# A change to a kernel

A Trainium2 kernel in Tile for eight cores. Each change is traced through the code before it is run; then its result is given, and at the end why.

## The inputs

From the reference program:

~~~python
kernel_name = 'mk_macaron_d1_jaxref_r8_bac1ad'
~~~

The reference program's inputs, by name, type and shape, before any split over the cores:

~~~text
L0_attn_x: bfloat16 [8, 256, 128]
L0_attn_norm_w: bfloat16 [128]
L0_attn_Wq: bfloat16 [128, 128]
L0_attn_bq: bfloat16 [128]
L0_attn_Wk: bfloat16 [128, 128]
L0_attn_bk: bfloat16 [128]
L0_attn_Wv: bfloat16 [128, 128]
L0_attn_bv: bfloat16 [128]
L0_attn_Wo: bfloat16 [128, 128]
L0_attn_bo: bfloat16 [128]
L0_ffn_w_gate: bfloat16 [128, 8]
L0_ffn_b_gate: bfloat16 [8]
L0_ffn_W1: bfloat16 [8, 128, 512]
L0_ffn_b1: bfloat16 [8, 512]
L0_ffn_W2: bfloat16 [8, 512, 128]
L0_ffn_b2: bfloat16 [8, 128]
~~~

## The kernel

This version passes the check below.

~~~python
import math
from contextlib import ExitStack
from concourse import mybir
FP32 = mybir.dt.float32
BF16 = mybir.dt.bfloat16
ALU = mybir.AluOpType
ACT = mybir.ActivationFunctionType
AX = mybir.AxisListType
E = 8
H = 16
CHUNKS = ((0, 1), (1, 2), (2, 4), (4, 6), (6, 8))
def input_shard_spec():
    return {"L0_attn_x": (("core_a", "core_b", "hbm"), None, None)}
def kernel(tc, ins, outs):
    nc = tc.nc
    out = outs[0]
    x_in = ins["L0_attn_x"]
    es = ExitStack()
    with es:
        const = es.enter_context(tc.sbuf_pool(name="const", bufs=1))
        work = es.enter_context(tc.sbuf_pool(name="work", bufs=1))
        hpool = es.enter_context(tc.sbuf_pool(name="hp", bufs=6))
        psA = es.enter_context(tc.psum_pool(name="psA", bufs=4))
        psB = es.enter_context(tc.psum_pool(name="psB", bufs=3))
        psC = es.enter_context(tc.psum_pool(name="psC", bufs=1))
        def A(name, shape=(128, 512), dt=FP32):
            return psA.tile(list(shape), dt, name=name, tag="A")
        def B(name, shape=(128, 128), dt=FP32):
            return psB.tile(list(shape), dt, name=name, tag="B")
        x0 = const.tile([128, 2, 128], BF16, name="x0")
        W1 = const.tile([128, E, 512], BF16, name="W1")
        Wl = const.tile([128, E, 512], BF16, name="Wl")
        W2 = const.tile([128, E, 4, 128], BF16, name="W2")
        wg = const.tile([128, E], BF16, name="wg")
        bgb = const.tile([128, E], BF16, name="bgb")
        b2r = const.tile([E, 128], BF16, name="b2r")
        wqkvo = const.tile([128, 4, 128], BF16, name="wqkvo")
        brow = const.tile([5, 128], BF16, name="brow")
        nwb = const.tile([128, 128], BF16, name="nwb")
        def row(nm):
            return ins[nm][:].rearrange("(o e) -> o e", o=1)
        w1d, w2d = ins["L0_ffn_W1"], ins["L0_ffn_W2"]
        nc.sync.dma_start(out=x0[:], in_=x_in[0].rearrange("(t p) d -> p t d", p=128))
        nc.scalar.dma_start(out=W1[127:128, :, :], in_=ins["L0_ffn_b1"][:, :].unsqueeze(0))
        nc.scalar.dma_start(out=wg[:], in_=ins["L0_ffn_w_gate"][:, :])
        for a, b in CHUNKS:
            nc.sync.dma_start(out=W1[0:127, a:b, :], in_=w1d[a:b, 0:127, :].rearrange("e d m -> d e m"))
            nc.scalar.dma_start(out=Wl[0:127, a:b, :], in_=w1d[a:b, 127, :].unsqueeze(0).to_broadcast([127, b - a, 512]))
            nc.sync.dma_start(out=W2[:, a:b], in_=w2d[a:b].rearrange("e (p t) d -> p e t d", t=4))
        for j, nm in enumerate(("Wq", "Wk", "Wv", "Wo")):
            nc.sync.dma_start(out=wqkvo[:, j, :], in_=ins["L0_attn_" + nm][:, :])
        identf = const.tile([128, 128], FP32, name="identf")
        nc.gpsimd.memset(identf[:], 0.0)
        nc.gpsimd.affine_select(out=identf[:], in_=identf[:], compare_op=ALU.not_equal, fill=1.0, base=0,
                                pattern=[[-1, 128]], channel_multiplier=1)
        mhalf = const.tile([128, 1], FP32, name="mhalf")
        nc.vector.memset(mhalf[:], -0.5)
        xTs = {}
        for k in ("a0", "a1", "b0", "b1"):
            xTs[k] = const.tile([128, 128], BF16, name="xT" + k)
            nc.vector.memset(xTs[k][:], 1.0)
        ident = const.tile([128, 128], BF16, name="ident")
        nc.vector.tensor_copy(ident[:], identf[:])
        wg32 = const.tile([128, E], FP32, name="wg32")
        nc.vector.tensor_copy(wg32[:], wg[:])
        nc.gpsimd.dma_start(out=bgb[:], in_=row("L0_ffn_b_gate").to_broadcast([128, E]))
        def rsqrt(var, eps, nm):
            v = work.tile([128, 1], FP32, name="v" + nm)
            r = work.tile([128, 1], FP32, name="r" + nm)
            nc.vector.tensor_scalar(v[:], var, eps[0], eps[1], ALU.mult, ALU.add)
            nc.gpsimd.tensor_tensor(r[:], v[:], mhalf[:], ALU.pow)
            return r
        def layer_stats(x, eps, nm):
            st = work.tile([128, 6], FP32, name="st" + nm)
            mv = work.tile([128, 2], FP32, name="mv" + nm)
            nc.vector.bn_stats(out=st[:], in_=x)
            nc.vector.bn_aggr(out=mv[:], in_=st[:])
            return mv, rsqrt(mv[:, 1:2], eps, nm)
        late = {}
        def ffn(x, dst, f, t):
            nm = "%s%d" % (f, t)
            mv, rs = layer_stats(x, (1.0, 1e-5), nm)
            xn = work.tile([128, 128], FP32, name="xn" + nm)
            nc.vector.tensor_scalar(xn[:], x, mv[:, 0:1], rs[:], ALU.subtract, ALU.mult)
            pt = B("pt" + nm)
            nc.tensor.transpose(pt[:], xn[:], identf[:])
            xT = xTs[nm]
            nc.vector.tensor_copy(xT[0:127, :], pt[0:127, :])
            xT32 = work.tile([128, 128], FP32, name="xT32" + nm)
            nc.scalar.copy(xT32[:], pt[:])
            yield
            hs = {}
            acc = work.tile([128, 128], FP32, name="acc" + nm)
            def up(e):
                ph = A("ph%d" % e + nm, (128, 4, 128))
                for mt in range(4):
                    nc.tensor.matmul(ph[:, mt, :], W1[:, e, mt::4], xT[:], start=True, stop=True)
                hs[e] = hpool.tile([128, 4, 128], BF16, name="h%d" % e + nm, tag="h%d" % t)
                nc.scalar.activation(hs[e][:], ph[:], ACT.Relu)
            up(0)
            yield
            pg = B("pg" + nm, (128, E))
            nc.tensor.matmul(pg[:], xT32[:], wg32[:], start=True, stop=True)
            lg = work.tile([128, E], FP32, name="lg" + nm)
            nc.vector.tensor_tensor(lg[:], pg[:], bgb[:], ALU.add)
            mx = work.tile([128, 8], FP32, name="mx" + nm)
            ix = work.tile([128, 8], mybir.dt.uint32, name="ix" + nm)
            nc.vector.max(mx[:], lg[:])
            nmx = work.tile([128, 1], FP32, name="nmx" + nm)
            nc.vector.tensor_scalar(nmx[:], mx[:, 0:1], -1.0, math.log(2.0), ALU.mult, ALU.add)
            se = work.tile([128, 1], FP32, name="se" + nm)
            ex = work.tile([128, E], FP32, name="ex" + nm)
            nc.scalar.activation(ex[:], lg[:], ACT.Exp, bias=nmx[:], accum_out=se[:])
            nc.vector.max_index(ix[:], mx[:], lg[:])
            ixf = work.tile([128, 1], FP32, name="ixf" + nm)
            nc.vector.tensor_copy(ixf[:], ix[:, 0:1])
            hp = work.tile([128, 1], FP32, name="hp" + nm)
            nc.vector.reciprocal(hp[:], se[:])
            w = work.tile([128, E], FP32, name="w" + nm)
            nc.vector.tensor_scalar(w[:], iota8[:], ixf[:], hp[:], ALU.is_equal, ALU.mult)
            up(1)
            yield
            def down(e):
                py = B("py%d" % e + nm)
                for mt in range(4):
                    nc.tensor.matmul(py[:], hs[e][:, mt, :], W2[:, e, mt, :], start=(mt == 0), stop=(mt == 3))
                o = dst if e == E - 1 else acc[:]
                nc.vector.scalar_tensor_tensor(o, py[:], w[:, e:e + 1], x if e == 0 else acc[:], ALU.mult, ALU.add)
            for s in range(2, E + 2):
                if s < E:
                    up(s)
                down(s - 2)
                if s == 4:
                    wb = work.tile([128, E], BF16, name="wb" + nm)
                    nc.vector.tensor_copy(wb[:], w[:])
                    pw = B("pw" + nm, (E, 128), BF16)
                    nc.tensor.transpose(pw[:], wb[:], ident[:])
                    wT = work.tile([E, 128], BF16, name="wT" + nm)
                    nc.vector.tensor_copy(wT[:], pw[:])
                    pc = B("pc" + nm)
                    nc.tensor.matmul(pc[:], wT[:], b2r[:], start=True, stop=True)
                    nc.vector.tensor_tensor(acc[:], pc[:], acc[:], ALU.add)
                yield
        iota8 = const.tile([128, E], FP32, name="iota8")
        x1 = [const.tile([128, 128], FP32, name="x1%d" % t) for t in range(2)]
        x2 = [const.tile([128, 128], FP32, name="x2%d" % t) for t in range(2)]
        mine = [const.tile([128, 128], BF16, name="mine%d" % t) for t in range(2)]
        f0 = ffn(x0[:, 0, :], x1[0][:], "a", 0)
        f1 = ffn(x0[:, 1, :], x1[1][:], "a", 1)
        next(f0)
        next(f1)
        nc.gpsimd.iota(iota8[:], pattern=[[1, E]], base=0, channel_multiplier=0, allow_small_or_imprecise_dtypes=True)
        nc.gpsimd.dma_start(out=b2r[:], in_=ins["L0_ffn_b2"][:, :])
        for j, nm in enumerate(("attn_bq", "attn_bk", "attn_bv", "attn_bo", "attn_norm_w")):
            nc.gpsimd.dma_start(out=brow[j:j + 1, :], in_=row("L0_" + nm))
        nc.gpsimd.dma_start(out=nwb[:], in_=row("L0_attn_norm_w").to_broadcast([128, 128]))
        keep = const.tile([128, 128], BF16, name="keep")
        nc.gpsimd.memset(keep[:], 1.0)
        nc.gpsimd.affine_select(out=keep[:], in_=keep[:], compare_op=ALU.is_ge, fill=0.0, base=0,
                                pattern=[[1, 128]], channel_multiplier=-1)
        va = [const.tile([128, H, 9], BF16, name="va%d" % t) for t in range(2)]
        for t in range(2):
            nc.gpsimd.memset(va[t][:], 1.0)
        fix = iter(CHUNKS)
        def shift():
            c = next(fix, None)
            if c is not None:
                a, b = c
                nc.vector.tensor_tensor(W1[0:127, a:b, :], W1[0:127, a:b, :], Wl[0:127, a:b, :], ALU.subtract)
        shift()
        next(f0)
        shift()
        next(f0)
        next(f1)
        shift()
        next(f0)
        next(f1)
        shift()
        next(f0)
        next(f1)
        shift()
        for _ in range(2):
            next(f0)
            next(f1)
        pw = A("pwT", (128, 4, 128), BF16)
        for j in range(4):
            nc.tensor.transpose(pw[:, j, :], wqkvo[:, j, :], ident[:])
        pbr = B("pbr", (128, 6), BF16)
        nc.tensor.transpose(pbr[:, 0:5], brow[:], ident[0:5, 0:5])
        bcol = const.tile([128, 6], FP32, name="bcol")
        nc.vector.tensor_copy(bcol[:, 0:5], pbr[:, 0:5])
        bcolb = const.tile([128, 6], BF16, name="bcolb")
        nc.vector.tensor_copy(bcolb[:, 0:5], pbr[:, 0:5])
        WT = const.tile([128, 4, 128], BF16, name="WT")
        nc.vector.tensor_scalar(WT[:, 0:3, :], pw[:, 0:3, :], bcol[:, 4:5], None, ALU.mult)
        nc.vector.tensor_copy(WT[:, 3, :], pw[:, 3, :])
        pbo = B("pbo")
        nc.tensor.matmul(pbo[:], bcolb[:, 2:3].to_broadcast([128, 128]), WT[:, 3, :], start=True, stop=False)
        nc.tensor.matmul(pbo[:], bcolb[:, 3:4].to_broadcast([128, 128]), ident[:], start=False, stop=True)
        bob = const.tile([128, 128], FP32, name="bob")
        nc.vector.tensor_copy(bob[:], pbo[:])
        jm = const.tile([128, 4], FP32, name="jm")
        nc.vector.tensor_reduce(jm[:], ident[:].rearrange("p (i j d) -> p j i d", i=4, j=4), AX.XY, ALU.add)
        jmb = const.tile([128, 4, 128], BF16, name="jmb")
        nc.gpsimd.tensor_copy(jmb[:], jm[:].unsqueeze(2).to_broadcast([128, 4, 128]))
        kT = [const.tile([128, 128], BF16, name="kT%d" % t) for t in range(2)]
        qT = [const.tile([128, 128], BF16, name="qT%d" % t) for t in range(2)]
        qz = [const.tile([128, 4, 128], BF16, name="qz%d" % t) for t in range(2)]
        res = [const.tile([128, 128], FP32, name="res%d" % t) for t in range(2)]
        def qkv(t):
            mv, rs = layer_stats(x1[t][:], (1.0 + 1e-6, 1e-11), "m%d" % t)
            xc = work.tile([128, 128], BF16, name="xc%d" % t)
            nc.vector.tensor_scalar(xc[:], x1[t][:], mv[:, 0:1], rs[:], ALU.subtract, ALU.mult)
            pt = B("ptm%d" % t, dt=BF16)
            nc.tensor.transpose(pt[:], xc[:], ident[:])
            xcT = work.tile([128, 128], BF16, name="xcT%d" % t)
            nc.vector.tensor_copy(xcT[:], pt[:])
            pk = B("pk%d" % t, (128, 2, 128))
            nc.tensor.matmul(pk[:, 0, :], WT[:, 0, :], xcT[:], start=True, stop=True)
            nc.tensor.matmul(pk[:, 1, :], WT[:, 1, :], xcT[:], start=True, stop=True)
            pv = B("pv%d" % t)
            nc.tensor.matmul(pv[:], xcT[:], WT[:, 2, :], start=True, stop=True)
            nc.vector.tensor_scalar(qT[t][:], pk[:, 0, :], bcol[:, 0:1], 8.0 ** -0.5, ALU.add, ALU.mult)
            nc.vector.tensor_tensor(qz[t][:], qT[t][:].unsqueeze(1).to_broadcast([128, 4, 128]), jmb[:], ALU.mult)
            nc.scalar.activation(kT[t][:], pk[:, 1, :], ACT.Identity, bias=bcol[:, 1:2])
            nc.scalar.copy(va[t][:, :, 0:8], pv[:].rearrange("p (h d) -> p h d", d=8))
            xa = work.tile([128, 128], FP32, name="xa%d" % t)
            nc.gpsimd.tensor_scalar(xa[:], x1[t][:], mv[:, 0:1], rs[:], ALU.subtract, ALU.mult)
            nc.gpsimd.tensor_tensor(xa[:], xa[:], nwb[:], ALU.mult)
            nc.gpsimd.tensor_tensor(xa[:], xa[:], bob[:], ALU.add)
            nc.gpsimd.tensor_tensor(res[t][:], xa[:], x1[t][:], ALU.add)
        po = {}
        def scores(t, i):
            r = slice(32 * i, 32 * i + 32)
            Ps = []
            for kt in range(t + 1):
                s = A("s%d%d%d" % (t, i, kt), (128, 4, 128))
                nc.tensor.matmul(s[:], kT[kt][r, :], qz[t][r, :, :], start=True, stop=True)
                P = hpool.tile([128, 4, 128], BF16, name="P%d%d%d" % (t, i, kt), tag="P")
                nc.scalar.activation(P[:], s[:], ACT.Exp)
                if kt == t:
                    nc.vector.tensor_tensor(P[:], P[:], keep[:].unsqueeze(1).to_broadcast([128, 4, 128]), ALU.mult)
                Ps.append(P)
            return Ps
        def values(t, i, Ps):
            for j in range(4):
                h = 4 * i + j
                for kt in range(t + 1):
                    nc.tensor.matmul(po[t][:, h, :], Ps[kt][:, j, :], va[kt][:, h, :], start=(kt == 0), stop=(kt == t))
        def post(t):
            rec = work.tile([128, H], FP32, name="rec%d" % t)
            nc.vector.reciprocal(rec[:], po[t][:, :, 8])
            ob = work.tile([128, H, 8], BF16, name="ob%d" % t)
            nc.vector.tensor_tensor(ob[:], po[t][:, :, 0:8], rec[:].unsqueeze(2).to_broadcast([128, H, 8]), ALU.mult)
            pt = B("pto%d" % t, dt=BF16)
            nc.tensor.transpose(pt[:], ob[:].rearrange("p h d -> p (h d)"), ident[:])
            oT = work.tile([128, 128], BF16, name="oT%d" % t)
            nc.vector.tensor_copy(oT[:], pt[:])
            pp = B("pp%d" % t)
            nc.tensor.matmul(pp[:], oT[:], WT[:, 3, :], start=True, stop=True)
            nc.vector.tensor_tensor(x2[t][:], pp[:], res[t][:], ALU.add)
        def attend(t):
            po[t] = psC.tile([128, H, 9], FP32, name="po%d" % t, tag="C")
            prev = None
            for i in range(4):
                Ps = scores(t, i)
                if prev is not None:
                    values(t, i - 1, prev)
                prev = Ps
            values(t, 3, prev)
        for _ in f0:
            next(f1, None)
        qkv(0)
        for _ in f1:
            pass
        attend(0)
        qkv(1)
        post(0)
        attend(1)
        g0 = ffn(x2[0][:], mine[0][:], "b", 0)
        g1 = ffn(x2[1][:], mine[1][:], "b", 1)
        next(g0)
        next(g0)
        next(g0)
        post(1)
        next(g0)
        next(g1)
        for _ in g0:
            pass
        def gather(t):
            every = const.tile([128, 8, 128], BF16, name="every%d" % t)
            with tc.collective(replica_groups=[list(range(8))], shared_outs=[every[:]], sems=1) as cc:
                (recv,) = cc.sems
                cc.remote_dma_broadcast_einops(every[:], mine[t][:], remote_sem=recv, repeat="R p f -> S p R f")
                cc.wait_inc(recv, 16, acquire=[every[:]])
            nc.sync.dma_start(out=out[:, 128 * t:128 * t + 128, :].rearrange("r p d -> p r d"), in_=every[:])
        for _ in g1:
            pass
        gather(0)
        gather(1)
~~~

## The check

Each version is built for the chip and then run in the instruction-level simulator with its race detector on. The run must end, and the outputs must be finite and agree with the reference within bounds. A version can fail by a data race, a semaphore race, a deadlock, NaN or inf, wrong values, a read of memory that it has not written, or a refusal by the build. The simulator fills memory that was never written with NaN and refuses most reads of bytes that still belong to an earlier tile. Tile gives a tile its slot at its first write; tiles of one tag take their slots in the order in which the code first writes them, while other ready work may be reordered; a deadlock over slots is found when the kernel is built. The race detector takes semaphore waits and drains, with what follows from them, as order. Queue order serves between TensorE's matmuls and transposes, except in the row-tile case below; on another engine it does not order a compute instruction's write after an earlier compute instruction's read, whatever the distance. It also counts as data races, when nothing orders them, two engines on one PSUM bank and 32-partition quadrant, reads included; two matmuls from different row tiles of one tiling mode into one bank and quadrant; and two Pool instructions in which different Q7 cores both read or both write the same 16 partitions, the cores being counted from each operand's start partition. A wait on an engine's compute instruction covers its earlier compute instructions. Most reads of SBUF or PSUM bytes last written under another tensor's name are refused, padding included.

## Change 1, to the kernel above

~~~diff
--- before.py
+++ after.py
@@ -7,8 +7,9 @@
 ACT = mybir.ActivationFunctionType
 AX = mybir.AxisListType
 E = 8
+WARM = 8
 H = 16
-CHUNKS = ((0, 1), (1, 2), (2, 4), (4, 6), (6, 8))
+NB = 4
 def input_shard_spec():
     return {"L0_attn_x": (("core_a", "core_b", "hbm"), None, None)}
 def kernel(tc, ins, outs):
@@ -27,266 +28,303 @@
             return psA.tile(list(shape), dt, name=name, tag="A")
         def B(name, shape=(128, 128), dt=FP32):
             return psB.tile(list(shape), dt, name=name, tag="B")
-        x0 = const.tile([128, 2, 128], BF16, name="x0")
-        W1 = const.tile([128, E, 512], BF16, name="W1")
-        Wl = const.tile([128, E, 512], BF16, name="Wl")
-        W2 = const.tile([128, E, 4, 128], BF16, name="W2")
-        wg = const.tile([128, E], BF16, name="wg")
-        bgb = const.tile([128, E], BF16, name="bgb")
-        b2r = const.tile([E, 128], BF16, name="b2r")
-        wqkvo = const.tile([128, 4, 128], BF16, name="wqkvo")
-        brow = const.tile([5, 128], BF16, name="brow")
-        nwb = const.tile([128, 128], BF16, name="nwb")
-        def row(nm):
-            return ins[nm][:].rearrange("(o e) -> o e", o=1)
-        w1d, w2d = ins["L0_ffn_W1"], ins["L0_ffn_W2"]
-        nc.sync.dma_start(out=x0[:], in_=x_in[0].rearrange("(t p) d -> p t d", p=128))
-        nc.scalar.dma_start(out=W1[127:128, :, :], in_=ins["L0_ffn_b1"][:, :].unsqueeze(0))
-        nc.scalar.dma_start(out=wg[:], in_=ins["L0_ffn_w_gate"][:, :])
-        for a, b in CHUNKS:
-            nc.sync.dma_start(out=W1[0:127, a:b, :], in_=w1d[a:b, 0:127, :].rearrange("e d m -> d e m"))
-            nc.scalar.dma_start(out=Wl[0:127, a:b, :], in_=w1d[a:b, 127, :].unsqueeze(0).to_broadcast([127, b - a, 512]))
-            nc.sync.dma_start(out=W2[:, a:b], in_=w2d[a:b].rearrange("e (p t) d -> p e t d", t=4))
-        for j, nm in enumerate(("Wq", "Wk", "Wv", "Wo")):
-            nc.sync.dma_start(out=wqkvo[:, j, :], in_=ins["L0_attn_" + nm][:, :])
-        identf = const.tile([128, 128], FP32, name="identf")
-        nc.gpsimd.memset(identf[:], 0.0)
-        nc.gpsimd.affine_select(out=identf[:], in_=identf[:], compare_op=ALU.not_equal, fill=1.0, base=0,
-                                pattern=[[-1, 128]], channel_multiplier=1)
-        mhalf = const.tile([128, 1], FP32, name="mhalf")
-        nc.vector.memset(mhalf[:], -0.5)
-        xTs = {}
-        for k in ("a0", "a1", "b0", "b1"):
-            xTs[k] = const.tile([128, 128], BF16, name="xT" + k)
-            nc.vector.memset(xTs[k][:], 1.0)
-        ident = const.tile([128, 128], BF16, name="ident")
-        nc.vector.tensor_copy(ident[:], identf[:])
-        wg32 = const.tile([128, E], FP32, name="wg32")
-        nc.vector.tensor_copy(wg32[:], wg[:])
-        nc.gpsimd.dma_start(out=bgb[:], in_=row("L0_ffn_b_gate").to_broadcast([128, E]))
-        def rsqrt(var, eps, nm):
-            v = work.tile([128, 1], FP32, name="v" + nm)
-            r = work.tile([128, 1], FP32, name="r" + nm)
-            nc.vector.tensor_scalar(v[:], var, eps[0], eps[1], ALU.mult, ALU.add)
-            nc.gpsimd.tensor_tensor(r[:], v[:], mhalf[:], ALU.pow)
-            return r
-        def layer_stats(x, eps, nm):
-            st = work.tile([128, 6], FP32, name="st" + nm)
-            mv = work.tile([128, 2], FP32, name="mv" + nm)
-            nc.vector.bn_stats(out=st[:], in_=x)
-            nc.vector.bn_aggr(out=mv[:], in_=st[:])
-            return mv, rsqrt(mv[:, 1:2], eps, nm)
-        late = {}
-        def ffn(x, dst, f, t):
-            nm = "%s%d" % (f, t)
-            mv, rs = layer_stats(x, (1.0, 1e-5), nm)
-            xn = work.tile([128, 128], FP32, name="xn" + nm)
-            nc.vector.tensor_scalar(xn[:], x, mv[:, 0:1], rs[:], ALU.subtract, ALU.mult)
-            pt = B("pt" + nm)
-            nc.tensor.transpose(pt[:], xn[:], identf[:])
-            xT = xTs[nm]
-            nc.vector.tensor_copy(xT[0:127, :], pt[0:127, :])
-            xT32 = work.tile([128, 128], FP32, name="xT32" + nm)
-            nc.scalar.copy(xT32[:], pt[:])
-            yield
-            hs = {}
-            acc = work.tile([128, 128], FP32, name="acc" + nm)
-            def up(e):
-                ph = A("ph%d" % e + nm, (128, 4, 128))
-                for mt in range(4):
-                    nc.tensor.matmul(ph[:, mt, :], W1[:, e, mt::4], xT[:], start=True, stop=True)
-                hs[e] = hpool.tile([128, 4, 128], BF16, name="h%d" % e + nm, tag="h%d" % t)
-                nc.scalar.activation(hs[e][:], ph[:], ACT.Relu)
-            up(0)
-            yield
-            pg = B("pg" + nm, (128, E))
-            nc.tensor.matmul(pg[:], xT32[:], wg32[:], start=True, stop=True)
-            lg = work.tile([128, E], FP32, name="lg" + nm)
-            nc.vector.tensor_tensor(lg[:], pg[:], bgb[:], ALU.add)
-            mx = work.tile([128, 8], FP32, name="mx" + nm)
-            ix = work.tile([128, 8], mybir.dt.uint32, name="ix" + nm)
-            nc.vector.max(mx[:], lg[:])
-            nmx = work.tile([128, 1], FP32, name="nmx" + nm)
-            nc.vector.tensor_scalar(nmx[:], mx[:, 0:1], -1.0, math.log(2.0), ALU.mult, ALU.add)
-            se = work.tile([128, 1], FP32, name="se" + nm)
-            ex = work.tile([128, E], FP32, name="ex" + nm)
-            nc.scalar.activation(ex[:], lg[:], ACT.Exp, bias=nmx[:], accum_out=se[:])
-            nc.vector.max_index(ix[:], mx[:], lg[:])
-            ixf = work.tile([128, 1], FP32, name="ixf" + nm)
-            nc.vector.tensor_copy(ixf[:], ix[:, 0:1])
-            hp = work.tile([128, 1], FP32, name="hp" + nm)
-            nc.vector.reciprocal(hp[:], se[:])
-            w = work.tile([128, E], FP32, name="w" + nm)
-            nc.vector.tensor_scalar(w[:], iota8[:], ixf[:], hp[:], ALU.is_equal, ALU.mult)
-            up(1)
-            yield
-            def down(e):
-                py = B("py%d" % e + nm)
-                for mt in range(4):
-                    nc.tensor.matmul(py[:], hs[e][:, mt, :], W2[:, e, mt, :], start=(mt == 0), stop=(mt == 3))
-                o = dst if e == E - 1 else acc[:]
-                nc.vector.scalar_tensor_tensor(o, py[:], w[:, e:e + 1], x if e == 0 else acc[:], ALU.mult, ALU.add)
-            for s in range(2, E + 2):
-                if s < E:
-                    up(s)
-                down(s - 2)
-                if s == 4:
-                    wb = work.tile([128, E], BF16, name="wb" + nm)
-                    nc.vector.tensor_copy(wb[:], w[:])
-                    pw = B("pw" + nm, (E, 128), BF16)
-                    nc.tensor.transpose(pw[:], wb[:], ident[:])
-                    wT = work.tile([E, 128], BF16, name="wT" + nm)
-                    nc.vector.tensor_copy(wT[:], pw[:])
-                    pc = B("pc" + nm)
-                    nc.tensor.matmul(pc[:], wT[:], b2r[:], start=True, stop=True)
-                    nc.vector.tensor_tensor(acc[:], pc[:], acc[:], ALU.add)
-                yield
-        iota8 = const.tile([128, E], FP32, name="iota8")
-        x1 = [const.tile([128, 128], FP32, name="x1%d" % t) for t in range(2)]
-        x2 = [const.tile([128, 128], FP32, name="x2%d" % t) for t in range(2)]
-        mine = [const.tile([128, 128], BF16, name="mine%d" % t) for t in range(2)]
-        f0 = ffn(x0[:, 0, :], x1[0][:], "a", 0)
-        f1 = ffn(x0[:, 1, :], x1[1][:], "a", 1)
-        next(f0)
-        next(f1)
-        nc.gpsimd.iota(iota8[:], pattern=[[1, E]], base=0, channel_multiplier=0, allow_small_or_imprecise_dtypes=True)
-        nc.gpsimd.dma_start(out=b2r[:], in_=ins["L0_ffn_b2"][:, :])
-        for j, nm in enumerate(("attn_bq", "attn_bk", "attn_bv", "attn_bo", "attn_norm_w")):
-            nc.gpsimd.dma_start(out=brow[j:j + 1, :], in_=row("L0_" + nm))
-        nc.gpsimd.dma_start(out=nwb[:], in_=row("L0_attn_norm_w").to_broadcast([128, 128]))
-        keep = const.tile([128, 128], BF16, name="keep")
-        nc.gpsimd.memset(keep[:], 1.0)
-        nc.gpsimd.affine_select(out=keep[:], in_=keep[:], compare_op=ALU.is_ge, fill=0.0, base=0,
-                                pattern=[[1, 128]], channel_multiplier=-1)
-        va = [const.tile([128, H, 9], BF16, name="va%d" % t) for t in range(2)]
-        for t in range(2):
-            nc.gpsimd.memset(va[t][:], 1.0)
-        fix = iter(CHUNKS)
-        def shift():
-            c = next(fix, None)
-            if c is not None:
-                a, b = c
-                nc.vector.tensor_tensor(W1[0:127, a:b, :], W1[0:127, a:b, :], Wl[0:127, a:b, :], ALU.subtract)
-        shift()
-        next(f0)
-        shift()
-        next(f0)
-        next(f1)
-        shift()
-        next(f0)
-        next(f1)
-        shift()
-        next(f0)
-        next(f1)
-        shift()
-        for _ in range(2):
-            next(f0)
-            next(f1)
-        pw = A("pwT", (128, 4, 128), BF16)
-        for j in range(4):
-            nc.tensor.transpose(pw[:, j, :], wqkvo[:, j, :], ident[:])
-        pbr = B("pbr", (128, 6), BF16)
-        nc.tensor.transpose(pbr[:, 0:5], brow[:], ident[0:5, 0:5])
-        bcol = const.tile([128, 6], FP32, name="bcol")
-        nc.vector.tensor_copy(bcol[:, 0:5], pbr[:, 0:5])
-        bcolb = const.tile([128, 6], BF16, name="bcolb")
-        nc.vector.tensor_copy(bcolb[:, 0:5], pbr[:, 0:5])
-        WT = const.tile([128, 4, 128], BF16, name="WT")
-        nc.vector.tensor_scalar(WT[:, 0:3, :], pw[:, 0:3, :], bcol[:, 4:5], None, ALU.mult)
-        nc.vector.tensor_copy(WT[:, 3, :], pw[:, 3, :])
-        pbo = B("pbo")
-        nc.tensor.matmul(pbo[:], bcolb[:, 2:3].to_broadcast([128, 128]), WT[:, 3, :], start=True, stop=False)
-        nc.tensor.matmul(pbo[:], bcolb[:, 3:4].to_broadcast([128, 128]), ident[:], start=False, stop=True)
-        bob = const.tile([128, 128], FP32, name="bob")
-        nc.vector.tensor_copy(bob[:], pbo[:])
-        jm = const.tile([128, 4], FP32, name="jm")
-        nc.vector.tensor_reduce(jm[:], ident[:].rearrange("p (i j d) -> p j i d", i=4, j=4), AX.XY, ALU.add)
-        jmb = const.tile([128, 4, 128], BF16, name="jmb")
-        nc.gpsimd.tensor_copy(jmb[:], jm[:].unsqueeze(2).to_broadcast([128, 4, 128]))
-        kT = [const.tile([128, 128], BF16, name="kT%d" % t) for t in range(2)]
-        qT = [const.tile([128, 128], BF16, name="qT%d" % t) for t in range(2)]
-        qz = [const.tile([128, 4, 128], BF16, name="qz%d" % t) for t in range(2)]
-        res = [const.tile([128, 128], FP32, name="res%d" % t) for t in range(2)]
-        def qkv(t):
-            mv, rs = layer_stats(x1[t][:], (1.0 + 1e-6, 1e-11), "m%d" % t)
-            xc = work.tile([128, 128], BF16, name="xc%d" % t)
-            nc.vector.tensor_scalar(xc[:], x1[t][:], mv[:, 0:1], rs[:], ALU.subtract, ALU.mult)
-            pt = B("ptm%d" % t, dt=BF16)
-            nc.tensor.transpose(pt[:], xc[:], ident[:])
-            xcT = work.tile([128, 128], BF16, name="xcT%d" % t)
-            nc.vector.tensor_copy(xcT[:], pt[:])
-            pk = B("pk%d" % t, (128, 2, 128))
-            nc.tensor.matmul(pk[:, 0, :], WT[:, 0, :], xcT[:], start=True, stop=True)
-            nc.tensor.matmul(pk[:, 1, :], WT[:, 1, :], xcT[:], start=True, stop=True)
-            pv = B("pv%d" % t)
-            nc.tensor.matmul(pv[:], xcT[:], WT[:, 2, :], start=True, stop=True)
-            nc.vector.tensor_scalar(qT[t][:], pk[:, 0, :], bcol[:, 0:1], 8.0 ** -0.5, ALU.add, ALU.mult)
-            nc.vector.tensor_tensor(qz[t][:], qT[t][:].unsqueeze(1).to_broadcast([128, 4, 128]), jmb[:], ALU.mult)
-            nc.scalar.activation(kT[t][:], pk[:, 1, :], ACT.Identity, bias=bcol[:, 1:2])
-            nc.scalar.copy(va[t][:, :, 0:8], pv[:].rearrange("p (h d) -> p h d", d=8))
-            xa = work.tile([128, 128], FP32, name="xa%d" % t)
-            nc.gpsimd.tensor_scalar(xa[:], x1[t][:], mv[:, 0:1], rs[:], ALU.subtract, ALU.mult)
-            nc.gpsimd.tensor_tensor(xa[:], xa[:], nwb[:], ALU.mult)
-            nc.gpsimd.tensor_tensor(xa[:], xa[:], bob[:], ALU.add)
-            nc.gpsimd.tensor_tensor(res[t][:], xa[:], x1[t][:], ALU.add)
-        po = {}
-        def scores(t, i):
-            r = slice(32 * i, 32 * i + 32)
-            Ps = []
-            for kt in range(t + 1):
-                s = A("s%d%d%d" % (t, i, kt), (128, 4, 128))
-                nc.tensor.matmul(s[:], kT[kt][r, :], qz[t][r, :, :], start=True, stop=True)
-                P = hpool.tile([128, 4, 128], BF16, name="P%d%d%d" % (t, i, kt), tag="P")
-                nc.scalar.activation(P[:], s[:], ACT.Exp)
-                if kt == t:
-                    nc.vector.tensor_tensor(P[:], P[:], keep[:].unsqueeze(1).to_broadcast([128, 4, 128]), ALU.mult)
-                Ps.append(P)
-            return Ps
-        def values(t, i, Ps):
+        with tc.manual_schedule():
+            x0 = const.tile([128, 2, 128], BF16, name="x0")
+            W1 = const.tile([128, E, 512], BF16, name="W1")
+            wl = const.tile([1, NB, 512], BF16, name="wl")
+            Wl = const.tile([128, E - NB, 512], BF16, name="Wl")
+            W2 = const.tile([128, E, 4, 128], BF16, name="W2")
+            wg = const.tile([128, E], BF16, name="wg")
+            bgb = const.tile([128, E], BF16, name="bgb")
+            b2r = const.tile([E, 128], BF16, name="b2r")
+            wqkvo = const.tile([128, 4, 128], BF16, name="wqkvo")
+            brow = const.tile([5, 128], BF16, name="brow")
+            nwb = const.tile([128, 128], BF16, name="nwb")
+            def row(nm):
+                return ins[nm][:].rearrange("(o e) -> o e", o=1)
+            w1d, w2d = ins["L0_ffn_W1"], ins["L0_ffn_W2"]
+            def load1(a, b):
+                nc.sync.dma_start(out=W1[0:127, a:b, :], in_=w1d[a:b, 0:127, :].rearrange("e d m -> d e m"))
+            def load2(a, b):
+                nc.sync.dma_start(out=W2[:, a:b], in_=w2d[a:b].rearrange("e (p t) d -> p e t d", t=4))
+            nc.sync.dma_start(out=x0[:], in_=x_in[0].rearrange("(t p) d -> p t d", p=128))
+            nc.sync.dma_start(out=wl[:], in_=w1d[0:NB, 127, :].unsqueeze(0))
+            load1(0, 2)
+            nc.sync.dma_start(out=wg[:], in_=ins["L0_ffn_w_gate"][:, :])
+            nc.sync.dma_start(out=W1[127:128, :, :], in_=ins["L0_ffn_b1"][:, :].unsqueeze(0))
+            nc.sync.dma_start(out=bgb[:], in_=row("L0_ffn_b_gate").to_broadcast([128, E]))
+            load2(0, 2)
+            load1(2, 4)
+            load2(2, 4)
+            load1(4, 6)
+            nc.sync.dma_start(out=Wl[0:127], in_=w1d[NB:E, 127, :].unsqueeze(0).to_broadcast([127, E - NB, 512]))
+            load2(4, 6)
+            load1(6, 8)
+            load2(6, 8)
+            for j, nm in enumerate(("Wq", "Wk", "Wv", "Wo")):
+                nc.sync.dma_start(out=wqkvo[:, j, :], in_=ins["L0_attn_" + nm][:, :])
+            zero = const.tile([128, 512], BF16, name="zero")
+            nc.vector.memset(zero[:], 0.0)
+            mhalf = const.tile([128, 1], FP32, name="mhalf")
+            nc.vector.memset(mhalf[:], -0.5)
+            warm = work.tile([128, 1], FP32, name="warm")
+            nc.scalar.activation(warm[:], mhalf[:], ACT.Exp)
+            ones = const.tile([1, 128], BF16, name="ones")
+            nc.vector.memset(ones[:], 1.0)
+            xTs = {}
+            for k in ("a0", "a1", "b0", "b1"):
+                xTs[k] = const.tile([128, 128], BF16, name="xT" + k)
+                nc.vector.memset(xTs[k][:], 1.0)
+            identf = const.tile([128, 128], FP32, name="identf")
+            nc.gpsimd.memset(identf[:], 0.0)
+            nc.gpsimd.affine_select(out=identf[:], in_=identf[:], compare_op=ALU.not_equal, fill=1.0, base=0,
+                                    pattern=[[-1, 128]], channel_multiplier=1)
+            iota8 = const.tile([128, E], FP32, name="iota8")
+            nc.gpsimd.iota(iota8[:], pattern=[[1, E]], base=0, channel_multiplier=0, allow_small_or_imprecise_dtypes=True)
+            ident = const.tile([128, 128], BF16, name="ident")
+            wg32 = const.tile([128, E], FP32, name="wg32")
+            pz = A("pz")
+            for _ in range(WARM):
+                nc.tensor.matmul(pz[:], zero[:, 0:128], zero[:], start=True, stop=True)
+            def rsqrt(var, eps, nm):
+                v = work.tile([128, 1], FP32, name="v" + nm)
+                r = work.tile([128, 1], FP32, name="r" + nm)
+                nc.vector.tensor_scalar(v[:], var, eps[0], eps[1], ALU.mult, ALU.add)
+                nc.gpsimd.tensor_tensor(r[:], v[:], mhalf[:], ALU.pow)
+                return r
+            def layer_stats(x, eps, nm):
+                st = work.tile([128, 6], FP32, name="st" + nm)
+                mv = work.tile([128, 2], FP32, name="mv" + nm)
+                nc.vector.bn_stats(out=st[:], in_=x)
+                nc.vector.bn_aggr(out=mv[:], in_=st[:])
+                return mv, rsqrt(mv[:, 1:2], eps, nm)
+            def ffn(x, dst, f, t):
+                nm = "%s%d" % (f, t)
+                mv, rs = layer_stats(x, (1.0, 1e-5), nm)
+                yield
+                xn = work.tile([128, 128], FP32, name="xn" + nm)
+                nc.vector.tensor_scalar(xn[:], x, mv[:, 0:1], rs[:], ALU.subtract, ALU.mult)
+                pt = B("pt" + nm)
+                nc.tensor.transpose(pt[:], xn[:], identf[:])
+                yield
+                xT = xTs[nm]
+                nc.vector.tensor_copy(xT[0:127, :], pt[0:127, :])
+                xT32 = work.tile([128, 128], FP32, name="xT32" + nm)
+                nc.scalar.copy(xT32[:], pt[:])
+                yield
+                hs = {}
+                acc = work.tile([128, 128], FP32, name="acc" + nm)
+                def up(e):
+                    ph = A("ph%d" % e + nm, (128, 4, 128))
+                    for mt in range(4):
+                        nc.tensor.matmul(ph[:, mt, :], W1[:, e, mt::4], xT[:], start=True, stop=True)
+                    hs[e] = hpool.tile([128, 4, 128], BF16, name="h%d" % e + nm, tag="h%d" % t)
+                    nc.scalar.activation(hs[e][:], ph[:], ACT.Relu)
+                up(0)
+                yield
+                pg = B("pg" + nm, (128, E))
+                nc.tensor.matmul(pg[:], xT32[:], wg32[:], start=True, stop=True)
+                lg = work.tile([128, E], FP32, name="lg" + nm)
+                nc.vector.tensor_tensor(lg[:], pg[:], bgb[:], ALU.add)
+                mx = work.tile([128, 8], FP32, name="mx" + nm)
+                ix = work.tile([128, 8], mybir.dt.uint32, name="ix" + nm)
+                nc.vector.max(mx[:], lg[:])
+                nmx = work.tile([128, 1], FP32, name="nmx" + nm)
+                nc.vector.tensor_scalar(nmx[:], mx[:, 0:1], -1.0, math.log(2.0), ALU.mult, ALU.add)
+                se = work.tile([128, 1], FP32, name="se" + nm)
+                ex = work.tile([128, E], FP32, name="ex" + nm)
+                nc.scalar.activation(ex[:], lg[:], ACT.Exp, bias=nmx[:], accum_out=se[:])
+                up(1)
+                yield
+                nc.vector.max_index(ix[:], mx[:], lg[:])
+                ixf = work.tile([128, 1], FP32, name="ixf" + nm)
+                nc.vector.tensor_copy(ixf[:], ix[:, 0:1])
+                hp = work.tile([128, 1], FP32, name="hp" + nm)
+                nc.vector.reciprocal(hp[:], se[:])
+                w = work.tile([128, E], FP32, name="w" + nm)
+                nc.vector.tensor_scalar(w[:], iota8[:], ixf[:], hp[:], ALU.is_equal, ALU.mult)
+                def down(e):
+                    py = B("py%d" % e + nm)
+                    for mt in range(4):
+                        nc.tensor.matmul(py[:], hs[e][:, mt, :], W2[:, e, mt, :], start=(mt == 0), stop=(mt == 3))
+                    o = dst if e == E - 1 else acc[:]
+                    nc.vector.scalar_tensor_tensor(o, py[:], w[:, e:e + 1], x if e == 0 else acc[:], ALU.mult, ALU.add)
+                for s in range(2, E + 2):
+                    if s < E:
+                        up(s)
+                    down(s - 2)
+                    if s == 4:
+                        wb = work.tile([128, E], BF16, name="wb" + nm)
+                        nc.vector.tensor_copy(wb[:], w[:])
+                        pw = B("pw" + nm, (E, 128), BF16)
+                        nc.tensor.transpose(pw[:], wb[:], ident[:])
+                        wT = work.tile([E, 128], BF16, name="wT" + nm)
+                        nc.vector.tensor_copy(wT[:], pw[:])
+                        pc = B("pc" + nm)
+                        nc.tensor.matmul(pc[:], wT[:], b2r[:], start=True, stop=True)
+                        nc.vector.tensor_tensor(acc[:], pc[:], acc[:], ALU.add)
+                    yield
+            def shift(e):
+                if e < NB:
+                    pl = A("pl%d" % e)
+                    nc.tensor.matmul(pl[:], ones[:], wl[:, e, :], start=True, stop=True)
+                    nc.vector.tensor_tensor(W1[0:127, e, :], W1[0:127, e, :], pl[0:127, :], ALU.subtract)
+                else:
+                    nc.vector.tensor_tensor(W1[0:127, e, :], W1[0:127, e, :], Wl[0:127, e - NB, :], ALU.subtract)
+            x1 = [const.tile([128, 128], FP32, name="x1%d" % t) for t in range(2)]
+            x2 = [const.tile([128, 128], FP32, name="x2%d" % t) for t in range(2)]
+            mine = [const.tile([128, 128], BF16, name="mine%d" % t) for t in range(2)]
+            f0 = ffn(x0[:, 0, :], x1[0][:], "a", 0)
+            f1 = ffn(x0[:, 1, :], x1[1][:], "a", 1)
+            def run(*gens):
+                for g in gens:
+                    next(g, None)
+            nc.vector.tensor_copy(ident[:], identf[:])
+            run(f0, f1)
+            nc.vector.tensor_copy(wg32[:], wg[:])
+            shift(0)
+            run(f0, f1)
+            shift(1)
+            run(f0, f1)
+            run(f0)
+            run(f1)
+            shift(2)
+            run(f0)
+            run(f1)
+            shift(3)
+            run(f0, f1)
+            shift(4)
+            run(f0, f1)
+            shift(5)
+            run(f0, f1)
+            shift(6)
+            run(f0, f1)
+            shift(7)
+            nc.gpsimd.dma_start(out=b2r[:], in_=ins["L0_ffn_b2"][:, :])
+            for j, nm in enumerate(("attn_bq", "attn_bk", "attn_bv", "attn_bo", "attn_norm_w")):
+                nc.gpsimd.dma_start(out=brow[j:j + 1, :], in_=row("L0_" + nm))
+            nc.gpsimd.dma_start(out=nwb[:], in_=row("L0_attn_norm_w").to_broadcast([128, 128]))
+            keep = const.tile([128, 128], BF16, name="keep")
+            nc.gpsimd.memset(keep[:], 1.0)
+            nc.gpsimd.affine_select(out=keep[:], in_=keep[:], compare_op=ALU.is_ge, fill=0.0, base=0,
+                                    pattern=[[1, 128]], channel_multiplier=-1)
+            va = [const.tile([128, H, 9], BF16, name="va%d" % t) for t in range(2)]
+            for t in range(2):
+                nc.gpsimd.memset(va[t][:], 1.0)
+            run(f0, f1)
+            pw = A("pwT", (128, 4, 128), BF16)
             for j in range(4):
-                h = 4 * i + j
+                nc.tensor.transpose(pw[:, j, :], wqkvo[:, j, :], ident[:])
+            pbr = B("pbr", (128, 6), BF16)
+            nc.tensor.transpose(pbr[:, 0:5], brow[:], ident[0:5, 0:5])
+            bcol = const.tile([128, 6], FP32, name="bcol")
+            nc.vector.tensor_copy(bcol[:, 0:5], pbr[:, 0:5])
+            bcolb = const.tile([128, 6], BF16, name="bcolb")
+            nc.vector.tensor_copy(bcolb[:, 0:5], pbr[:, 0:5])
+            WT = const.tile([128, 4, 128], BF16, name="WT")
+            nc.vector.tensor_scalar(WT[:, 0:3, :], pw[:, 0:3, :], bcol[:, 4:5], None, ALU.mult)
+            nc.vector.tensor_copy(WT[:, 3, :], pw[:, 3, :])
+            pbo = B("pbo")
+            nc.tensor.matmul(pbo[:], bcolb[:, 2:3].to_broadcast([128, 128]), WT[:, 3, :], start=True, stop=False)
+            nc.tensor.matmul(pbo[:], bcolb[:, 3:4].to_broadcast([128, 128]), ident[:], start=False, stop=True)
+            bob = const.tile([128, 128], FP32, name="bob")
+            nc.vector.tensor_copy(bob[:], pbo[:])
+            jm = const.tile([128, 4], FP32, name="jm")
+            nc.vector.tensor_reduce(jm[:], ident[:].rearrange("p (i j d) -> p j i d", i=4, j=4), AX.XY, ALU.add)
+            jmb = const.tile([128, 4, 128], BF16, name="jmb")
+            nc.gpsimd.tensor_copy(jmb[:], jm[:].unsqueeze(2).to_broadcast([128, 4, 128]))
+            kT = [const.tile([128, 128], BF16, name="kT%d" % t) for t in range(2)]
+            qT = [const.tile([128, 128], BF16, name="qT%d" % t) for t in range(2)]
+            qz = [const.tile([128, 4, 128], BF16, name="qz%d" % t) for t in range(2)]
+            res = [const.tile([128, 128], FP32, name="res%d" % t) for t in range(2)]
+            def qkv(t):
+                mv, rs = layer_stats(x1[t][:], (1.0 + 1e-6, 1e-11), "m%d" % t)
+                yield
+                xc = work.tile([128, 128], BF16, name="xc%d" % t)
+                nc.vector.tensor_scalar(xc[:], x1[t][:], mv[:, 0:1], rs[:], ALU.subtract, ALU.mult)
+                pt = B("ptm%d" % t, dt=BF16)
+                nc.tensor.transpose(pt[:], xc[:], ident[:])
+                yield
+                xcT = work.tile([128, 128], BF16, name="xcT%d" % t)
+                nc.vector.tensor_copy(xcT[:], pt[:])
+                pk = B("pk%d" % t, (128, 2, 128))
+                nc.tensor.matmul(pk[:, 0, :], WT[:, 0, :], xcT[:], start=True, stop=True)
+                nc.tensor.matmul(pk[:, 1, :], WT[:, 1, :], xcT[:], start=True, stop=True)
+                pv = B("pv%d" % t)
+                nc.tensor.matmul(pv[:], xcT[:], WT[:, 2, :], start=True, stop=True)
+                yield
+                nc.vector.tensor_scalar(qT[t][:], pk[:, 0, :], bcol[:, 0:1], 8.0 ** -0.5, ALU.add, ALU.mult)
+                nc.scalar.activation(kT[t][:], pk[:, 1, :], ACT.Identity, bias=bcol[:, 1:2])
+                nc.vector.tensor_tensor(qz[t][:], qT[t][:].unsqueeze(1).to_broadcast([128, 4, 128]), jmb[:], ALU.mult)
+                nc.scalar.copy(va[t][:, :, 0:8], pv[:].rearrange("p (h d) -> p h d", d=8))
+                xa = work.tile([128, 128], FP32, name="xa%d" % t)
+                nc.gpsimd.tensor_scalar(xa[:], x1[t][:], mv[:, 0:1], rs[:], ALU.subtract, ALU.mult)
+                nc.gpsimd.tensor_tensor(xa[:], xa[:], nwb[:], ALU.mult)
+                nc.gpsimd.tensor_tensor(xa[:], xa[:], bob[:], ALU.add)
+                nc.gpsimd.tensor_tensor(res[t][:], xa[:], x1[t][:], ALU.add)
+                yield
+            po = {}
+            def scores(t, i):
+                r = slice(32 * i, 32 * i + 32)
+                Ps = []
                 for kt in range(t + 1):
-                    nc.tensor.matmul(po[t][:, h, :], Ps[kt][:, j, :], va[kt][:, h, :], start=(kt == 0), stop=(kt == t))
-        def post(t):
-            rec = work.tile([128, H], FP32, name="rec%d" % t)
-            nc.vector.reciprocal(rec[:], po[t][:, :, 8])
-            ob = work.tile([128, H, 8], BF16, name="ob%d" % t)
-            nc.vector.tensor_tensor(ob[:], po[t][:, :, 0:8], rec[:].unsqueeze(2).to_broadcast([128, H, 8]), ALU.mult)
-            pt = B("pto%d" % t, dt=BF16)
-            nc.tensor.transpose(pt[:], ob[:].rearrange("p h d -> p (h d)"), ident[:])
-            oT = work.tile([128, 128], BF16, name="oT%d" % t)
-            nc.vector.tensor_copy(oT[:], pt[:])
-            pp = B("pp%d" % t)
-            nc.tensor.matmul(pp[:], oT[:], WT[:, 3, :], start=True, stop=True)
-            nc.vector.tensor_tensor(x2[t][:], pp[:], res[t][:], ALU.add)
-        def attend(t):
-            po[t] = psC.tile([128, H, 9], FP32, name="po%d" % t, tag="C")
-            prev = None
-            for i in range(4):
-                Ps = scores(t, i)
-                if prev is not None:
-                    values(t, i - 1, prev)
-                prev = Ps
-            values(t, 3, prev)
-        for _ in f0:
-            next(f1, None)
-        qkv(0)
-        for _ in f1:
-            pass
-        attend(0)
-        qkv(1)
-        post(0)
-        attend(1)
-        g0 = ffn(x2[0][:], mine[0][:], "b", 0)
-        g1 = ffn(x2[1][:], mine[1][:], "b", 1)
-        next(g0)
-        next(g0)
-        next(g0)
-        post(1)
-        next(g0)
-        next(g1)
-        for _ in g0:
-            pass
+                    s = A("s%d%d%d" % (t, i, kt), (128, 4, 128))
+                    nc.tensor.matmul(s[:], kT[kt][r, :], qz[t][r, :, :], start=True, stop=True)
+                    P = hpool.tile([128, 4, 128], BF16, name="P%d%d%d" % (t, i, kt), tag="P")
+                    nc.scalar.activation(P[:], s[:], ACT.Exp)
+                    if kt == t:
+                        nc.vector.tensor_tensor(P[:], P[:], keep[:].unsqueeze(1).to_broadcast([128, 4, 128]), ALU.mult)
+                    Ps.append(P)
+                return Ps
+            def values(t, i, Ps):
+                for j in range(4):
+                    h = 4 * i + j
+                    for kt in range(t + 1):
+                        nc.tensor.matmul(po[t][:, h, :], Ps[kt][:, j, :], va[kt][:, h, :], start=(kt == 0), stop=(kt == t))
+            def post(t):
+                rec = work.tile([128, H], FP32, name="rec%d" % t)
+                nc.vector.reciprocal(rec[:], po[t][:, :, 8])
+                ob = work.tile([128, H, 8], BF16, name="ob%d" % t)
+                nc.vector.tensor_tensor(ob[:], po[t][:, :, 0:8], rec[:].unsqueeze(2).to_broadcast([128, H, 8]), ALU.mult)
+                pt = B("pto%d" % t, dt=BF16)
+                nc.tensor.transpose(pt[:], ob[:].rearrange("p h d -> p (h d)"), ident[:])
+                yield
+                oT = work.tile([128, 128], BF16, name="oT%d" % t)
+                nc.vector.tensor_copy(oT[:], pt[:])
+                pp = B("pp%d" % t)
+                nc.tensor.matmul(pp[:], oT[:], WT[:, 3, :], start=True, stop=True)
+                yield
+                nc.vector.tensor_tensor(x2[t][:], pp[:], res[t][:], ALU.add)
+            def attend(t):
+                po[t] = psC.tile([128, H, 9], FP32, name="po%d" % t, tag="C")
+                prev = None
+                for i in range(4):
+                    Ps = scores(t, i)
+                    yield
+                    if prev is not None:
+                        values(t, i - 1, prev)
+                    prev = Ps
+                yield
+                values(t, 3, prev)
+            q0, q1, a0, a1, p0, p1 = qkv(0), qkv(1), attend(0), attend(1), post(0), post(1)
+            for _ in f0:
+                next(f1, None)
+            run(q0, f1, q0, f1, q0, f1, q0, f1)
+            for _ in f1:
+                pass
+            run(q0, q1, a0, q1, a0, a0, q1, a0, q1, a0, q1)
+            for _ in a0:
+                pass
+            g0 = ffn(x2[0][:], mine[0][:], "b", 0)
+            g1 = ffn(x2[1][:], mine[1][:], "b", 1)
+            run(a1, p0, a1, p0, p0, a1, g0, a1, g0, a1, g0, a1, g0, g0)
+            for _ in a1:
+                pass
+            run(p1, g0, p1, g0, p1, g0, g1, g0, g1, g0, g1)
+            for _ in g0:
+                pass
+            for _ in g1:
+                pass
         def gather(t):
             every = const.tile([128, 8, 128], BF16, name="every%d" % t)
             with tc.collective(replica_groups=[list(range(8))], shared_outs=[every[:]], sems=1) as cc:
@@ -294,7 +332,5 @@
                 cc.remote_dma_broadcast_einops(every[:], mine[t][:], remote_sem=recv, repeat="R p f -> S p R f")
                 cc.wait_inc(recv, 16, acquire=[every[:]])
             nc.sync.dma_start(out=out[:, 128 * t:128 * t + 128, :].rearrange("r p d -> p r d"), in_=every[:])
-        for _ in g1:
-            pass
         gather(0)
         gather(1)
~~~

### Trace

1. The hunks, in the diff's order.
 - Constants: `WARM = 8` and `NB = 4` replace `CHUNKS`.
 - `with tc.manual_schedule():` wraps everything up to the gathers.
 - Loads: all early loads move to `nc.sync`. New `wl` is [1,4,512], `Wl` shrinks to [128,4,512].
 - Set-up: new `zero`, `warm` and `ones`. `iota8` moves up. `pz` (tag A) takes eight warm-up matmuls.
 - `ffn` gains yields after the statistics and after the transpose, and `max_index` to `w` move behind the fifth yield.
 - `shift(e)` becomes per expert: experts 0-3 broadcast `wl` by a K=1 matmul into an A tile, experts 4-7 subtract `Wl`.
 - The driver: `run(...)` sequences interleave f0, f1 and eight shifts. The Pool DMAs into `b2r`, `brow` and `nwb`, with `keep` and `va`, come after `shift(7)`.
 - `qkv`, `post` and `attend` become generators (tags B, A, P, C). The last g1 loop moves before `gather`.

2. `shift(0..3)`. The line is `nc.tensor.matmul(pl[:], ones[:], wl[:, e, :], start=True, stop=True)`. The stationary operand is [1,128] and the moving operand [1,512], both starting at partition 0, so the output is [128,512] fp32. That is 2048 bytes, exactly one bank. The subtract has one PSUM input, `pl[0:127, :]`, and one SBUF input, `W1[0:127, e, :]`. The PSUM page of the Trainium skill allows at most one PSUM tensor input to a VectorE instruction, so this is legal. Writers: `ones` by the vector memset, `wl` by the sync DMA of `w1d[0:NB, 127, :]`. Does expert e find its row? Index e runs 0..3 against NB = 4. It does.

3. `shift(4..7)` reads `Wl[0:127, e - NB, :]`, indices 0..3, filled by one DMA over partitions 0-126. Row 127 of `Wl` is neither written nor read. Row 127 of `W1` comes from the `L0_ffn_b1` DMA, and the shift stops at partition 126. Closed.

4. Stages of `ffn`, counted by yields: 1 statistics, 2 transpose, 3 xT copies, 4 up(0), 5 gate and up(1), 6 s=2, 7 s=3, 8 s=4, 9 s=5, 10 s=6, 11 s=7, 12 s=8, 13 s=9. The driver for the "a" pair then reads:
 - run → stage 1; shift(0); run → 2; shift(1); run → 3; run(f0), run(f1) → 4;
 - shift(2); run(f0), run(f1) → 5; shift(3); run → 6; shift(4); run → 7;
 - shift(5); run → 8; shift(6); run → 9; shift(7); then the Pool block with `b2r`; run → 10.

5. Does each expert's shift precede its first read in code order? up(0) at stage 4 follows shift(0), up(1) at 5 follows shift(1). up(2) at 6 follows shift(2), up(3) at 7 follows shift(3). up(4) at 8 follows shift(4), up(5) at 9 follows shift(5), and up(6) and up(7) follow shift(7). All W1 reads see shifted weights.

6. Stage 8, s=4, holds `nc.tensor.matmul(pc[:], wT[:], b2r[:], start=True, stop=True)`. Who writes `b2r` before it? The only writer in the file is `nc.gpsimd.dma_start(out=b2r[:], in_=ins["L0_ffn_b2"][:, :])`. In the unchanged kernel that DMA was traced right after the first `next(f0)` / `next(f1)`, well before s=4. In the changed code it stands after shift(7), and so after stage 9 of both generators.

7. Recounting to be sure, with f0 alone. The calls to f0 before the DMA are: after the ident copy (1), after shift(0) (2), after shift(1) (3), the lone `run(f0)` (4), after shift(2) (5), after shift(3) (6), after shift(4) (7), after shift(5) (8), after shift(6) (9). That is nine calls. Yields 1-5 lie before the loop, so call 6 runs s=2 and call 8 runs s=4. The `pc` matmul of tile "a0" is traced at call 8, two positions before the DMA. The same holds for f1.

8. Can reordering rescue it? Tile's dependencies follow the order in which instructions are traced: the matmul is recorded as a read of `b2r` with no earlier write, and the later DMA becomes a write after that read, so it waits for the matmul. The dependency points the wrong way under any schedule. `b2r` is `const.tile([E, 128], ...)` with no memset and no earlier tenant. The bytes are therefore never written at the read. The fault is certain on every schedule, whether the builder stops at a tile without a slot or the simulator meets unwritten memory. Were the read let through, the NaN would enter `acc`.

9. The other late Pool tiles. `brow` is first read by `nc.tensor.transpose(pbr[:, 0:5], brow[:], ...)`, after its five DMAs. `nwb` is first read in `qkv`, `keep` is read in `scores` after its memset and `affine_select`, and `va` is written in `qkv` after its memset. Those are in order. `iota8` is written before the generators start, and `wg32` is copied before stage 5. `ident` is copied before its first use in s=4.

10. Slots, with code order kept. Tag B has 3: stage 2 holds `pta0` and `pta1`, both read at stage 3. In `run(q0, f1, q0, f1, q0, f1, q0, f1)` f1 is already at its end: after stage 10, the f0 loop yields three times and advances f1 through s=7, 8, 9. `pk0` and `pv0` therefore meet no third B tile there. Tag A tiles are each read right after being written, apart from `pz`, which has no reader.

11. Tag C has one slot. `po[1]` is first written by `values(1, 0, ...)` on the third a1 call, since the second call yields after `scores(1, 1)`. The first p0 call, between a1 calls one and two, issues all reads of `po[0]`. That order holds. Tag P holds at most four live tiles for t=1 against six slots.

12. Later order. The g0 stage 1 read of `x2[0]` follows the third p0 call, which writes it. g1 first runs after the third p1 call, which writes `x2[1]`. q1 gets five calls, finishing its stage 4 before a1 starts. Nothing else breaks.

13. Forecast: the certain fault is the s=4 bias matmul reading `b2r` before its only write is traced. It comes ahead of any other possible failure and is best named a read of memory that was never written. A report as a build stop of another name, or as NaN, is the smaller possibility.

Verdict before the run: it reads memory that it has not written, or goes out of bounds (chance of passing: 3 in 100).

### Result

The version read memory that it had not written, or went out of bounds.

~~~text
concourse.bass_interp.WorkerFailure: Worker process crashed during simulation: 1 (exit code 1), 2 (exit code 1), 3 (exit code 1), 4 (exit code 1), 5 (exit code 1), 6 (exit code 1), 7 (exit code 1), 8 (exit code 1)
Worker 1 raised RuntimeError: Attempt to read data for sbuf tensor b2r_121 (id: 13) accessed memory that's uninitialized
(The other workers' errors are in this exception's `raised`, and on stderr.)
~~~

## Trying a fix

Step 6, with steps 7 and 8, found this fault. The message's `b2r_121` (id 13) is the tile `b2r`, and worker 1 reports the uninitialized read. The bias load must be traced before `s == 4`; directly after `iota8`, it precedes both generators and stays on the Pool queue.

~~~diff
--- before.py
+++ after.py
@@ -82,4 +82,5 @@
             iota8 = const.tile([128, E], FP32, name="iota8")
             nc.gpsimd.iota(iota8[:], pattern=[[1, E]], base=0, channel_multiplier=0, allow_small_or_imprecise_dtypes=True)
+            nc.gpsimd.dma_start(out=b2r[:], in_=ins["L0_ffn_b2"][:, :])
             ident = const.tile([128, 128], BF16, name="ident")
             wg32 = const.tile([128, E], FP32, name="wg32")
@@ -201,5 +202,4 @@
             run(f0, f1)
             shift(7)
-            nc.gpsimd.dma_start(out=b2r[:], in_=ins["L0_ffn_b2"][:, :])
             for j, nm in enumerate(("attn_bq", "attn_bk", "attn_bv", "attn_bo", "attn_norm_w")):
                 nc.gpsimd.dma_start(out=brow[j:j + 1, :], in_=row("L0_" + nm))
~~~

Both `pc` matmuls of the "a" pair are now traced after the only write of `b2r`, so each waits for that DMA. The count of DMAs and all space totals stay the same. `brow`, `nwb`, `keep` and `va` are already written before their first reads. The remaining risk is a second fault that the crash hid, in the new interleaving or at the gathers; the slot and stage orders recounted from the code show none. Chance of passing: 90 in 100.

The patched version passed the check.

The run confirms that `b2r` is written before both "a" reads and that no second fault was hidden; the patched version was not run on a chip. The patch cures the fault and adds no wait beyond load before matmul. It keeps the manual schedule, the broadcasts and the other late Pool loads, giving up only the late place of the `b2r` load. Placed just above `shift(5)`, the load would also precede the s=4 reads.

## Why change 1 failed

The rule comes from program order and the check's message: Tile derives a dependency from the accesses traced so far, so a read traced before a tile's only write gets nothing to wait for, and the later load becomes a write after a read.

Before the change, the load was traced when each generator had been advanced once, and that order protected the s=4 read.

A chip would be harmed too (not run): the matmul would use whatever SBUF held in place of the bias, and the code alone shows the load coming after it.

The trace in hindsight. The forecast was right. Steps 6 to 8 decided it and hold. Step 10 is loose, not false, in "f1 is already at its end: after stage 10, the f0 loop yields three times". The loop ends f0 on a fourth call, outside the body, so f1 has had 13 advances and is suspended after its last yield; its next call merely finishes it. The conclusion about B tiles stands, since no instruction remains. Step 8 left open whether the builder or the simulator would stop; the message shows the simulator did. Step 12's "Nothing else breaks" agrees with the pass of the patched version.

To carry over. When added yields, reordered driver calls or a moved load change how far generators advance before that load is traced, count the advances up to each first read and check that the load's line comes earlier.
